# Filler matmuls and intermediate waits on the tensor engine from the last layer's norms through routing to the first expert's gather

A Trainium2 kernel in raw Bass, reviewed for correctness before it was run.

## The reference

~~~python
import numpy as np
import jax
import jax.numpy as jnp
def _softmax(x, axis=-1):
    return jax.nn.softmax(x, axis=axis)
def _gelu(x):
    return jax.nn.gelu(x, approximate=True)
def _silu(x):
    return jax.nn.silu(x)
def _sigmoid(x):
    return jax.nn.sigmoid(x)
def _layernorm(x, axis=-1, eps=1e-05):
    m = jnp.mean(x, axis=axis, keepdims=True)
    v = jnp.var(x, axis=axis, keepdims=True)
    return (x - m) / jnp.sqrt(v + eps)
def _scatter_add(tgt, idx, src, axis=0):
    return tgt.at[idx].add(src)
def _segment_sum(src, seg, n):
    return jax.ops.segment_sum(src, seg, n)
kernel_name = 'mk_xattn_ffn_d2_seqx_r4_72b4b3'
def setup_inputs(seed: int=0):
    np.random.seed(seed)
    _w = jnp.asarray
    def _rec_inputs():
        import jax
        import jax.numpy as jnp
        _rk = jax.random.key(seed)
        x = -0.0002928 + 1 * jax.random.normal(jax.random.fold_in(_rk, 1), (8, 256, 256), jnp.float32)
        _lenS = 256 - jax.random.randint(jax.random.fold_in(_rk, 7), (8,), 0, max(1, 256 // 4) + 1, jnp.int32)
        _lenS2 = 256 - jax.random.randint(jax.random.fold_in(_rk, 8), (8,), 0, max(1, 256 // 4) + 1, jnp.int32)
        _ctx_1024P = jax.random.normal(jax.random.fold_in(_rk, 11), (8, 16, 256), jnp.float32)
        _ctx_1024c = jax.random.dirichlet(jax.random.fold_in(_rk, 511), 0.3 * jnp.ones((16,), jnp.float32), (8, 256))
        _ctx_1024t = jnp.einsum('bsk,bkd->bsd', _ctx_1024c, _ctx_1024P)
        _ctx_1024t = _ctx_1024t * jax.lax.rsqrt(jnp.mean(jnp.square(_ctx_1024t)) + 1e-12) * 0.953939
        ctx_1024 = -1.39393e-06 + 0.999914 * (_ctx_1024t + 0.3 * jax.random.normal(jax.random.fold_in(_rk, 611), (8, 256, 256), jnp.float32))
        fside_Bx16xSxS2_0 = -6.00028e-06 + 0.100001 * jax.random.normal(jax.random.fold_in(_rk, 13), (8, 16, 256, 256), jnp.float32)
        _validS = jnp.arange(256)[None, :] < _lenS[:, None]
        _validS2 = jnp.arange(256)[None, :] < _lenS2[:, None]
        _causal = jnp.tril(jnp.ones((256, 256), dtype=bool))
        mask_Bx1xSxS2_ik1 = jnp.where(jnp.broadcast_to(_validS2[:, None, None, :], (8, 1, 256, 256)), 1, 0).astype(jnp.int32)
        return (x, ctx_1024, fside_Bx16xSxS2_0, mask_Bx1xSxS2_ik1)
    x, ctx_1024, fside_Bx16xSxS2_0, mask_Bx1xSxS2_ik1 = _rec_inputs()
    def _L0_xattn_setup():
        import jax, jax.numpy as jnp
        import numpy as np
        import math
        BS, SEQ, EMBED, HEADS = (2, 512, 256, 16)
        HEAD_DIM = EMBED // HEADS
        key = jax.random.key(seed)
        kq, kk, kv, km, kw, kb = jax.random.split(key, 6)
        q = jax.random.normal(kq, (BS, SEQ, EMBED), dtype=jnp.float32)
        k = jax.random.normal(kk, (BS, SEQ, EMBED), dtype=jnp.float32)
        v = jax.random.normal(kv, (BS, SEQ, EMBED), dtype=jnp.float32)
        padding_mask = jax.random.randint(km, (BS, 1, SEQ, SEQ), 0, 2, dtype=jnp.int32)
        bound = 1.0 / math.sqrt(EMBED)
        W = jax.random.uniform(kw, (EMBED, EMBED), minval=-bound, maxval=bound, dtype=jnp.float32)
        b = jax.random.uniform(kb, (EMBED,), minval=-bound, maxval=bound, dtype=jnp.float32)
        return {'q': q, 'k': k, 'v': v, 'padding_mask': padding_mask, 'W': W, 'b': b}
    _L0_xattn_all = _L0_xattn_setup()
    _L0_xattn_in = {k: v for k, v in _L0_xattn_all.items() if k in ('W', 'b')}
    del _L0_xattn_all
    def _L0_ffn_setup():
        import jax, jax.numpy as jnp
        import numpy as np
        IN_FEATURES = 256
        ACT_BITS = 4
        def _hadamard(size: int) -> np.ndarray:
            h = np.array([[1.0]], dtype=np.float64)
            while h.shape[0] < size:
                h = np.block([[h, h], [h, -h]])
            return (h / np.sqrt(size)).astype(np.float32)
        def _quantize_activations(x, bits=ACT_BITS):
            pos = 2 ** (bits - 1) - 1
            neg = 2 ** (bits - 1)
            scale = jnp.clip(jnp.max(jnp.abs(jax.lax.stop_gradient(x)), axis=-1, keepdims=True), 1e-05) / pos
            q = jnp.clip(jnp.round(x / scale), -neg, pos) * scale
            return x + jax.lax.stop_gradient(q - x)
        def _ternary_quantize_ste(w):
            scale = jnp.clip(jnp.mean(jnp.abs(jax.lax.stop_gradient(w)), axis=1, keepdims=True), 1e-05)
            n = w / scale
            tern = jnp.where(n > 0.5, 1.0, jnp.where(n < -0.5, -1.0, 0.0))
            q = tern * scale
            return w + jax.lax.stop_gradient(q - w)
        key = jax.random.key(seed)
        k1, k2 = jax.random.split(key)
        x = jax.random.normal(k1, (8, 2048, IN_FEATURES), dtype=jnp.float32)
        bound = 1.0 / np.sqrt(IN_FEATURES)
        weight = jax.random.uniform(k2, (256, IN_FEATURES), dtype=jnp.float32, minval=-bound, maxval=bound)
        return {'x': x, 'weight': weight}
    _L0_ffn_all = _L0_ffn_setup()
    _L0_ffn_in = {k: v for k, v in _L0_ffn_all.items() if k in ('weight',)}
    del _L0_ffn_all
    def _L1_xattn_setup():
        import jax, jax.numpy as jnp
        import numpy as np
        import math
        H = 16
        D = 256
        FF = 1024
        DK = D // H
        EPS = 1e-05
        def layer_norm(x, g, b):
            mu = jnp.mean(x, axis=-1, keepdims=True)
            var = jnp.var(x, axis=-1, keepdims=True)
            return (x - mu) * jax.lax.rsqrt(var + EPS) * g + b
        key = jax.random.key(seed)
        ks = jax.random.split(key, 16)
        B, S = (2, 512)
        s = 1.0 / math.sqrt(D)
        return {'x_q': jax.random.normal(ks[0], (B, S, D), jnp.float32), 'x_kv': jax.random.normal(ks[1], (B, S, D), jnp.float32), 'bias': jax.random.normal(ks[2], (B, H, S, S), jnp.float32) * 0.1, 'Wq': jax.random.normal(ks[3], (D, D), jnp.float32) * s, 'Wk': jax.random.normal(ks[4], (D, D), jnp.float32) * s, 'Wv': jax.random.normal(ks[5], (D, D), jnp.float32) * s, 'Wo': jax.random.normal(ks[6], (D, D), jnp.float32) * s, 'W1': jax.random.normal(ks[7], (FF, D), jnp.float32) * s, 'b1': jnp.zeros((FF,), jnp.float32), 'W2': jax.random.normal(ks[8], (D, FF), jnp.float32) * (1.0 / math.sqrt(FF)), 'b2': jnp.zeros((D,), jnp.float32), 'g1': jnp.ones((D,), jnp.float32), 'be1': jnp.zeros((D,), jnp.float32), 'g2': jnp.ones((D,), jnp.float32), 'be2': jnp.zeros((D,), jnp.float32)}
    _L1_xattn_all = _L1_xattn_setup()
    _L1_xattn_in = {k: v for k, v in _L1_xattn_all.items() if k in ('Wq', 'Wk', 'Wv', 'Wo', 'W1', 'b1', 'W2', 'b2', 'g1', 'be1', 'g2', 'be2')}
    del _L1_xattn_all
    def _L1_ffn_setup():
        import jax, jax.numpy as jnp
        import numpy as np
        from math import ceil
        CAPACITY_FACTOR = 2.0
        MIN_CAPACITY = 4
        key = jax.random.key(seed)
        ks = jax.random.split(key, 4)
        B, S, D, Di, E = (4, 512, 256, 1024, 8)
        x = jax.random.normal(ks[0], (B, S, D), dtype=jnp.float32)
        Wr = jax.random.normal(ks[1], (D, E), dtype=jnp.float32) * D ** (-0.5)
        W1 = jax.random.normal(ks[2], (E, D, Di), dtype=jnp.float32) * D ** (-0.5)
        b1 = jnp.zeros((E, Di), dtype=jnp.float32)
        W2 = jax.random.normal(ks[3], (E, Di, D), dtype=jnp.float32) * Di ** (-0.5)
        b2 = jnp.zeros((E, D), dtype=jnp.float32)
        return {'x': x, 'Wr': Wr, 'W1': W1, 'b1': b1, 'W2': W2, 'b2': b2}
    _L1_ffn_all = _L1_ffn_setup()
    _L1_ffn_in = {k: v for k, v in _L1_ffn_all.items() if k in ('Wr', 'W1', 'b1', 'W2', 'b2')}
    del _L1_ffn_all
    return {'x': x, 'ctx_1024': ctx_1024, 'fside_Bx16xSxS2_0': fside_Bx16xSxS2_0, 'mask_Bx1xSxS2_ik1': mask_Bx1xSxS2_ik1, 'L0_xattn_W': _L0_xattn_in['W'], 'L0_xattn_b': _L0_xattn_in['b'], 'L0_ffn_weight': _L0_ffn_in['weight'], 'L1_xattn_Wq': _L1_xattn_in['Wq'], 'L1_xattn_Wk': _L1_xattn_in['Wk'], 'L1_xattn_Wv': _L1_xattn_in['Wv'], 'L1_xattn_Wo': _L1_xattn_in['Wo'], 'L1_xattn_W1': _L1_xattn_in['W1'], 'L1_xattn_b1': _L1_xattn_in['b1'], 'L1_xattn_W2': _L1_xattn_in['W2'], 'L1_xattn_b2': _L1_xattn_in['b2'], 'L1_xattn_g1': _L1_xattn_in['g1'], 'L1_xattn_be1': _L1_xattn_in['be1'], 'L1_xattn_g2': _L1_xattn_in['g2'], 'L1_xattn_be2': _L1_xattn_in['be2'], 'L1_ffn_Wr': _L1_ffn_in['Wr'], 'L1_ffn_W1': _L1_ffn_in['W1'], 'L1_ffn_b1': _L1_ffn_in['b1'], 'L1_ffn_W2': _L1_ffn_in['W2'], 'L1_ffn_b2': _L1_ffn_in['b2']}
def reference(x, ctx_1024, fside_Bx16xSxS2_0, mask_Bx1xSxS2_ik1, L0_xattn_W, L0_xattn_b, L0_ffn_weight, L1_xattn_Wq, L1_xattn_Wk, L1_xattn_Wv, L1_xattn_Wo, L1_xattn_W1, L1_xattn_b1, L1_xattn_W2, L1_xattn_b2, L1_xattn_g1, L1_xattn_be1, L1_xattn_g2, L1_xattn_be2, L1_ffn_Wr, L1_ffn_W1, L1_ffn_b1, L1_ffn_W2, L1_ffn_b2):
    import jax
    import jax.numpy as jnp
    def _L0_xattn_ref(q, k, v, padding_mask, W, b):
        import jax, jax.numpy as jnp
        import numpy as np
        import math
        BS, SEQ, EMBED, HEADS = (2, 512, 256, 16)
        HEAD_DIM = EMBED // HEADS
        bs, seq_len, embed_dim = q.shape
        qr = q.reshape(bs, seq_len, HEADS, HEAD_DIM).transpose(0, 2, 1, 3)
        kr = k.reshape(bs, seq_len, HEADS, HEAD_DIM).transpose(0, 2, 1, 3)
        vr = v.reshape(bs, seq_len, HEADS, HEAD_DIM).transpose(0, 2, 1, 3)
        scale = 1.0 / math.sqrt(HEAD_DIM)
        scores = jnp.einsum('bhqd,bhkd->bhqk', qr, kr) * scale
        scores = jnp.where(padding_mask == 0, jnp.float32(-1000000000.0), scores)
        probs = jax.nn.softmax(scores, axis=-1)
        out = jnp.einsum('bhqk,bhkd->bhqd', probs, vr)
        out = out.transpose(0, 2, 1, 3).reshape(bs, seq_len, embed_dim)
        return out @ W.T + b
    def _L0_ffn_ref(x, weight):
        import jax, jax.numpy as jnp
        import numpy as np
        IN_FEATURES = 256
        ACT_BITS = 4
        def _hadamard(size: int) -> np.ndarray:
            h = np.array([[1.0]], dtype=np.float64)
            while h.shape[0] < size:
                h = np.block([[h, h], [h, -h]])
            return (h / np.sqrt(size)).astype(np.float32)
        def _quantize_activations(x, bits=ACT_BITS):
            pos = 2 ** (bits - 1) - 1
            neg = 2 ** (bits - 1)
            scale = jnp.clip(jnp.max(jnp.abs(jax.lax.stop_gradient(x)), axis=-1, keepdims=True), 1e-05) / pos
            q = jnp.clip(jnp.round(x / scale), -neg, pos) * scale
            return x + jax.lax.stop_gradient(q - x)
        def _ternary_quantize_ste(w):
            scale = jnp.clip(jnp.mean(jnp.abs(jax.lax.stop_gradient(w)), axis=1, keepdims=True), 1e-05)
            n = w / scale
            tern = jnp.where(n > 0.5, 1.0, jnp.where(n < -0.5, -1.0, 0.0))
            q = tern * scale
            return w + jax.lax.stop_gradient(q - w)
        H = jnp.asarray(_hadamard(IN_FEATURES))
        xh = x @ H
        xq = _quantize_activations(xh)
        wq = _ternary_quantize_ste(weight)
        return jnp.einsum('bsi,oi->bso', xq, wq)
    def _L1_xattn_ref(x_q, x_kv, bias, Wq, Wk, Wv, Wo, W1, b1, W2, b2, g1, be1, g2, be2):
        import jax, jax.numpy as jnp
        import numpy as np
        import math
        H = 16
        D = 256
        FF = 1024
        DK = D // H
        EPS = 1e-05
        def layer_norm(x, g, b):
            mu = jnp.mean(x, axis=-1, keepdims=True)
            var = jnp.var(x, axis=-1, keepdims=True)
            return (x - mu) * jax.lax.rsqrt(var + EPS) * g + b
        B, S, _ = x_q.shape
        def split(x):
            return x.reshape(B, -1, H, DK).transpose(0, 2, 1, 3)
        q = split(x_q @ Wq.T)
        k = split(x_kv @ Wk.T)
        v = split(x_kv @ Wv.T)
        scores = jnp.einsum('bhqd,bhkd->bhqk', q, k) / math.sqrt(DK) + bias
        p = jax.nn.softmax(scores, axis=-1)
        o = jnp.einsum('bhqk,bhkd->bhqd', p, v)
        o = o.transpose(0, 2, 1, 3).reshape(B, S, D)
        x = x_q + o @ Wo.T
        h = jax.nn.gelu(layer_norm(x, g1, be1) @ W1.T + b1, approximate=False)
        x = x + h @ W2.T + b2
        return layer_norm(x, g2, be2)
    def _L1_ffn_ref(x, Wr, W1, b1, W2, b2):
        import jax, jax.numpy as jnp
        import numpy as np
        from math import ceil
        CAPACITY_FACTOR = 2.0
        MIN_CAPACITY = 4
        B, S, D = x.shape
        E = Wr.shape[1]
        N = B * S
        k = max(MIN_CAPACITY, ceil(N * CAPACITY_FACTOR / E))
        xt = x.reshape(N, D)
        scores = jax.nn.softmax(xt @ Wr, axis=-1)
        G, idx = jax.lax.top_k(scores.T, k)
        X_in = xt[idx]
        h = jax.nn.gelu(jnp.einsum('ekd,edh->ekh', X_in, W1) + b1[:, None, :], approximate=False)
        X_e = jnp.einsum('ekh,ehd->ekd', h, W2) + b2[:, None, :]
        contrib = (G[..., None] * X_e).reshape(E * k, D)
        out = jnp.zeros((N, D), dtype=x.dtype).at[idx.reshape(-1)].add(contrib)
        return out.reshape(B, S, D)
    x = x + _L0_xattn_ref(_layernorm(x, axis=-1), ctx_1024, ctx_1024, mask_Bx1xSxS2_ik1, L0_xattn_W, L0_xattn_b)
    x = x + _L0_ffn_ref(_layernorm(x, axis=-1), L0_ffn_weight)
    x = x + _L1_xattn_ref(_layernorm(x, axis=-1), ctx_1024, fside_Bx16xSxS2_0, L1_xattn_Wq, L1_xattn_Wk, L1_xattn_Wv, L1_xattn_Wo, L1_xattn_W1, L1_xattn_b1, L1_xattn_W2, L1_xattn_b2, L1_xattn_g1, L1_xattn_be1, L1_xattn_g2, L1_xattn_be2)
    x = x + _L1_ffn_ref(_layernorm(x, axis=-1), L1_ffn_Wr, L1_ffn_W1, L1_ffn_b1, L1_ffn_W2, L1_ffn_b2)
    return x
_drawn_inputs = setup_inputs
def setup_inputs(seed=0):
    import zlib
    import numpy as np
    out = dict(_drawn_inputs(seed))
    spreads = {'L1_xattn_b1': (0.0, 0.273),
     'L1_xattn_b2': (0.0, 0.1),
     'L1_xattn_g1': (1.0, 0.2),
     'L1_xattn_be1': (0.0, 0.1),
     'L1_xattn_g2': (1.0, 0.2),
     'L1_xattn_be2': (0.0, 0.1),
     'L1_ffn_b1': (0.0, 0.549),
     'L1_ffn_b2': (0.0, 0.375)}
    factors = {'fside_Bx16xSxS2_0': 8.0}
    for name, (base, spread) in spreads.items():
        noise = np.random.default_rng([zlib.crc32(name.encode()), seed]).standard_normal(out[name].shape)
        drawn = base * np.exp(spread * noise) if base else spread * noise
        out[name] = jnp.asarray(drawn.astype(out[name].dtype))
    for name, factor in factors.items():
        out[name] = (out[name] * factor).astype(out[name].dtype)
    return out
~~~

## The kernel before

This version passed the check below.

Parts that the change does not touch are left out, as marked.

~~~python
from contextlib import ExitStack
import numpy as np
import concourse.bass as bass
from concourse import mybir
ALU = mybir.AluOpType
ACT = mybir.ActivationFunctionType
AX_X = mybir.AxisListType.X
F32 = mybir.dt.float32
F32R = mybir.dt.float32r
BF16 = mybir.dt.bfloat16
FP16 = mybir.dt.float16
I32 = mybir.dt.int32
U32 = mybir.dt.uint32
P = 128
NB, SEQ, D = 8, 256, 256
H, DK = 16, 16
QT = SEQ // P
DC = D // P
FF = 1024
FC = FF // P
NTILE = NB * QT
E = 8
CAP = max(4, -(-NB * SEQ * 2 // E))
ST = CAP // P
PAIRS = H // 2
UNITS = QT * PAIRS
VW = 3 * DK + 1
EPS = 1e-5
MASKED = -1e30
ROUND = 12582912.0
NBITS = 30
LAG = 2
DIGIT = 3
ROUNDS = NBITS // DIGIT
CANDS = 2 ** DIGIT
GROUP, SLOTS = 4, 4
A, C = "A", "C"
SEGMENTS = ("A0", "A1", "A2", "C0", "A3", "C1", "A4", "C2", "A5", "C3", "A6", "C4", "A7", "C5", "C6", "C7")
PLACE = {(name[0], int(name[1])): g for g, name in enumerate(SEGMENTS)}
ALL_UNITS = len(SEGMENTS) * UNITS
LAST_SLOT = ALL_UNITS + 2 * UNITS
# ... lines 42 to 84 left out
AT = [slots_of(b) for b in range(NB)]
# ... lines 86 to 88 left out
def build(nc, a, out):
    with ExitStack() as ctx:
        def sb(name, shape, dt=F32):
            return ctx.enter_context(nc.sbuf_tensor(name, shape, dt))
        def psum(name, shape=(P, 512), dt=F32):
            return ctx.enter_context(nc.psum_tensor(name, list(shape), dt))
        def sem(name):
            return ctx.enter_context(nc.semaphore(name))
        normed_dram = nc.dram_tensor("normed_dram", [NB * SEQ, D], F32).ap()
        parts_dram = nc.dram_tensor("parts_dram", [2, 2, P, DC, SEQ], F32).ap()
# ... lines 99 to 128 left out
        def lay(name, shape, dt=F32):
            return layer_memory.enter_context(nc.sbuf_tensor(name, shape, dt))
# ... lines 131 to 172 left out
        with ExitStack() as start_memory:
            def start(name, shape):
                return start_memory.enter_context(nc.sbuf_tensor(name, shape, F32))
# ... lines 176 to 262 left out
        S = sems
        def wait_apart(eng, *counts):
            counts = [(x, v if isinstance(v, int) else eng.to_reg(v)) for x, v in counts]
            eng.wait_ge(ld["const"], 16 * N_CONST)
            for x, v in counts:
                wait(eng, x, v)
        def pe_transposes(bank, src, idn, last_sem):
            for c in range(DC):
                for t in range(QT):
# ... lines 272 to 274 left out
            ins.then_inc(last_sem, 1)
        def pe_tokens(bank, actT, weight, t):
            for c in range(DC):
                ins = nc.tensor.matmul(bank[:, t * D:(t + 1) * D], actT[:, c, t * P:(t + 1) * P],
                                       weight[:, c, :], start=(c == 0), stop=(c == DC - 1))
            return ins
        def pe_features(bank, actT, weight, o):
            for c in range(DC):
                ins = nc.tensor.matmul(bank[:, o * SEQ:(o + 1) * SEQ], weight[:, c, o * P:(o + 1) * P],
# ... lines 284 to 322 left out
        def pe_values(pe, U):
# ... lines 324 to 331 left out
            for i, h in enumerate(unit_heads(u)):
                col = h % 8 * VW
                n = 0
                for kb in range(QT):
                    for part in (p_hi, p_lo):
                        ins = nc.tensor.matmul(ps_o[half][:, col:col + VW],
                                               part[:, U % 4, (i * QT + kb) * P:(i * QT + kb + 1) * P],
                                               v_parts[g % 2][:, kb, h, :],
# ... lines 340 to 354 left out
        def pe_rest(pe, t, b):
# ... lines 356 to 387 left out
            if t == at["qi"]:
                pe.wait_ge(S["q_int_ready"], b + 1)
                for c in range(DC):
                    for n in range(QT):
                        ins = nc.tensor.matmul(ps_m0_bf16(c * QT + n), q_int[:, n, c * P:(c + 1) * P],
                                               ident_b[:, :], start=True, stop=True, is_transpose=True)
                ins.then_inc(S["q_int_T"], 1)
            if t == at["tern"]:
# ... lines 396 to 436 left out
        def pe_finish(pe, t, b):
# ... lines 438 to 457 left out
            for hc in range(FC if b < NB - 1 else 0):
                if t == at["f1"][hc]:
                    if hc == 0:
                        pe.wait_ge(S["z_T_copied"], b + 1)
                    if hc == 2:
                        if b == 0:
                            pe.wait_ge(S["v_copied"], 2)
                        elif b < 6:
                            pe.wait_ge(S["logit_ready"], b)
                        else:
                            pe.wait_ge(S["yf_ready"], b)
# ... lines 469 to 472 left out
                    for c in range(DC):
                        ins = nc.tensor.matmul(ps_m[hc // 2 % 2][:, (hc % 2) * SEQ:(hc % 2 + 1) * SEQ],
                                               w_1[:, c, hc * P:(hc + 1) * P], nrmT[:, c, :],
                                               start=(c == 0), stop=(c == DC - 1))
                    if hc % 2 == 1:
                        ins.then_inc(S["f1_out"], 1)
            for n in range(FC if b < NB - 1 else 0):
                if t == at["f2"][n]:
                    if n == 0:
                        pe.wait_ge(S["gelu_done"], b + 1)
                        if b < 4:
                            pe.wait_ge(S["part_l"], part_number(A, b + 4, "q") + 1)
                        if b == 4:
                            pe.wait_ge(S["v_copied"], 7)
                        if b > 5:
                            pe.wait_ge(S["logit_ready"], b)
                    tile, quarter = divmod(n, 4)
                    for hc in (2 * quarter, 2 * quarter + 1):
                        ins = nc.tensor.matmul(ps_m[1][:, tile * D:(tile + 1) * D], hidT[:, hc, tile * P:(tile + 1) * P],
                                               w_2[:, hc, :], start=(hc == 0), stop=(hc == FC - 1))
                    if n == FC - 1:
                        ins.then_inc(S["f2_out"], 1)
            if b == NB - 1:
                pe_last_ffn(pe, t)
            if t == at["xr"]:
                pe.wait_ge(ln_done["R"], b + 1)
                if b < 5:
                    pe.wait_ge(S["v_copied"], b + 3 if b < 4 else 8)
                if b == 5:
                    pe.wait_ge(S["f1_copied"], 4 * 7)
                if b == 6:
                    pe.wait_ge(S["yf_ready"], 7)
                if b == 7:
                    pe.wait_ge(S["logit_ready"], 7)
                pe_transposes(ps_m[1], nrm["R"], ident, S["xr_T"])
            if t == at["logit"]:
                pe.wait_ge(S["xr_T_copied"], b + 1)
                for n in range(QT):
                    for c in range(DC):
                        ins = nc.tensor.matmul(ps_m[1][:, n * E:(n + 1) * E], nrmT_c[:, c, n * P:(n + 1) * P],
                                               w_r[:, c, :], start=(c == 0), stop=(c == DC - 1))
                ins.then_inc(S["logit_out"], 1)
        ps_last = [ps_s[0], ps_s[1], ps_t[0], ps_t[1]]
        def pe_last_ffn(pe, t):
            b = NB - 1
            for n in range(FC // 2):
                if t == AT[b]["f1"][2 * n]:
                    if n == 0:
                        pe.wait_ge(S["z_T_copied"], b + 1)
                        pe.wait_ge(neg_ready, ALL_UNITS)
                        pe.wait_ge(lo_ready, ALL_UNITS)
                    for hc in (2 * n, 2 * n + 1):
                        for c in range(DC):
                            ins = nc.tensor.matmul(ps_last[n][:, (hc % 2) * SEQ:(hc % 2 + 1) * SEQ],
                                                   w_1[:, c, hc * P:(hc + 1) * P], nrmT[:, c, :],
                                                   start=(c == 0), stop=(c == DC - 1))
                    ins.then_inc(S["f1_out"], 1)
            for n in range(FC // 2):
                if t == AT[b]["f2"][n]:
                    pe.wait_ge(S["gelu_done"], b + n + 1)
                    if n == 0:
                        pe.wait_ge(o_copied, ALL_UNITS // 4)
                    for hc in (2 * n, 2 * n + 1):
                        for tile in range(QT):
                            ins = nc.tensor.matmul(ps_o[tile][:, 0:D], hidT[:, hc, tile * P:(tile + 1) * P],
                                                   w_2[:, hc, :], start=(hc == 0), stop=(hc == FC - 1))
                    if n == FC // 2 - 1:
                        ins.then_inc(S["f2_out"], 1)
        def ps_m0_bf16(i):
            return ps_m[0][:, 0:256].bitcast(BF16)[:, i * P:(i + 1) * P]
        def pe_layers(pe):
            for t in range(-UNITS, LAST_SLOT):
                if t == 0:
                    pe_scores(pe, 0)
                    pe_scores(pe, 1)
                if 0 <= t < ALL_UNITS:
                    if t + 2 < ALL_UNITS:
                        pe_scores(pe, t + 2)
                    pe_prob_transposes(pe, t)
                if LAG <= t < ALL_UNITS + LAG:
                    pe_values(pe, t - LAG)
                pe_start(pe, t)
                for b in range(NB):
                    pe_prepare_a(pe, t, b)
                    pe_rest(pe, t, b)
                    pe_prepare_c(pe, t, b)
                    pe_finish(pe, t, b)
        def ve_ln_stats(ve, k, b, src):
            for t in range(QT):
                ins = nc.vector.bn_stats(st6[k][:, t, :], src(t))
            ins.then_inc(ln_bn[k], 1)
            ve.wait_ge(ln_bn[k], b + 1)
            for t in range(QT):
                ins = nc.vector.bn_aggr(mv[k][:, t, :], st6[k][:, t, :])
            ins.then_inc(ln_stats[k], 1)
        nrm_used = {"A": S["qa_T"], "B": S["hb_T"], "C": S["xc_T"], "F": S["z_T"], "G": S["x3_ready"], "R": S["xr_T"]}
        def ve_ln_apply(ve, k, b, src, dst=None):
            dst = nrm[k] if dst is None else dst
            ve.wait_ge(ln_rstd[k], b + 1)
            wait(ve, nrm_used[k], b)
            for t in range(QT):
# ... lines 574 to 578 left out
        def xpair(b):
            return x_all[:, 2 * b:2 * b + 2, :]
        def tokens(bank):
            return bank[:, :].rearrange("p (t d) -> p t d", t=QT)
        def ve_neg_scores(ve, U):
            kind, b, g, u = segment(U)
# ... lines 585 to 597 left out
        def ve_low_part(ve, U):
            wait(ve, pv_done, U - 3)
            ve.wait_ge(hi_ready, U + 1)
            nc.vector.tensor_tensor(p_lo[:, U % 4, :], ps_t[U % 2][:, :], p_hi[:, U % 4, :],
                                    ALU.subtract).then_inc(lo_ready, 1)
        def ve_part_low(ve, n, src, scale):
# ... lines 604 to 620 left out
        def ve_rest(ve, t, b):
# ... lines 622 to 630 left out
            if t == at["quant"][0]:
                step = b * 4
                ve.wait_ge(S["had_out"], b + 1)
                nc.vector.tensor_reduce(q_amax[:, :], tokens(ps_m[0]), AX_X,
                                        ALU.max, apply_absolute_value=True).then_inc(S["q_step"], 1)
                ve.wait_ge(S["q_step"], step + 1)
                nc.vector.tensor_scalar(q_scale[:, :], q_amax[:, :], 1e-5, 1.0 / 7.0,
# ... lines 638 to 675 left out
        def ve_finish(ve, t, b):
# ... lines 677 to 685 left out
            if t == at["y_ffn"]:
# ... lines 687 to 691 left out
                else:
                    for n in range(QT):
                        ins = nc.vector.tensor_tensor(y_of(b)[:, n, :], ps_o[n][:, 0:D], y_of(b)[:, n, :], ALU.add)
                    ins.then_inc(S["yf_ready"], 1)
            if t == at["ln_g"]:
# ... lines 697 to 700 left out
            if t == at["g_scale"] and b == NB - 1:
                ve.wait_ge(S["x3_ready"], b)
                ve.wait_ge(ln_stats["G"], b + 1)
                for n in range(QT):
                    ins = nc.vector.scalar_tensor_tensor(nrm["G"][:, n, :], y_of(b)[:, n, :], mv["G"][:, n, 0:1],
# ... lines 706 to 708 left out
                ve.wait_ge(S["g_added"], b + 1)
                ve.wait_ge(ln_rstd["G"], b + 1)
                for n in range(QT):
                    ins = nc.vector.scalar_tensor_tensor(x_all[:, 2 * b + n, :], nrm["G"][:, n, :], rstd["G"][:, n:n + 1],
                                                         x_all[:, 2 * b + n, :], ALU.mult, ALU.add)
                ins.then_inc(S["x3_ready"], 1)
            if t == at["ln_r"]:
                ve.wait_ge(S["x3_ready"], b + 1)
                ve_ln_stats(ve, "R", b, xtile(b))
            if t == at["ln_r_apply"]:
                wait(ve, S["stored_n"], b * 16)
                ve_ln_apply(ve, "R", b, xtile(b))
            if t == at["logit_copy"]:
                ve.wait_ge(S["logit_out"], b + 1)
                nc.vector.tensor_copy(logits[:, 2 * b:2 * b + 2, :],
                                      ps_m[1][:, 0:QT * E].rearrange("p (t e) -> p t e", t=QT)
                                      ).then_inc(S["logit_ready"], 1)
        def ve_o_inverse(ve, half):
            i = half % 2
# ... lines 728 to 757 left out
        def ac_high_part(ac, U):
            wait(ac, pv_done, U - 3)
            ac.wait_ge(pt_ready, U + 1)
            nc.scalar.activation(p_hi[:, U % 4, :], ps_t[U % 2][:, :], ACT.Copy).then_inc(hi_ready, 1)
        def ac_part_high(ac, n, src, scale):
            wait(ac, S["part_l"], n)
# ... lines 764 to 837 left out
        def ac_o_copy(ac, half):
            i = half % 2
            wait(ac, o_ready, half - 1)
            wait(ac, pv_done, 4 * half + 4)
            nc.scalar.copy(o_raw[:, i, :, :].rearrange("p h v -> p (h v)"), ps_o[i][:, 0:8 * VW]).then_inc(o_copied, 1)
        def ac_layers(ac):
            for t in range(-UNITS, LAST_SLOT):
# ... lines 845 to 860 left out
        def po_rstd(po, k, b):
            po.wait_ge(ln_stats[k], b + 1)
            nc.gpsimd.tensor_scalar(var_eps[k][:, :], mv[k][:, :, 1], EPS, None, ALU.add).then_inc(ln_eps[k], 1)
            po.wait_ge(ln_eps[k], b + 1)
            nc.gpsimd.tensor_tensor(rstd[k][:, :], var_eps[k][:, :], half_neg[:, :], ALU.pow).then_inc(ln_rstd[k], 1)
        def po_split_values(po, k, b, n, step_sem, ready_sem):
            raw = v_raw[k][:, :, :].rearrange("p t (h d) -> p t h d", h=H)
# ... lines 868 to 930 left out
        def po_finish(po, t, b):
# ... lines 932 to 950 left out
            if t == at["x3"] and b < NB - 1:
                po.wait_ge(S["g_added"], b + 1)
                nc.gpsimd.tensor_tensor(xpair(b), xpair(b), nrm["G"][:, :, :], ALU.add).then_inc(S["x3_ready"], 1)
            if t == at["ln_r"]:
                po_rstd(po, "R", b)
        def po_o_normalise(po, half):
# ... lines 957 to 969 left out
            dst = attn[:, qt, i * P:(i + 1) * P].rearrange("p (h d) -> p h d", h=8)
            nc.gpsimd.tensor_tensor(dst, o_sum[:, i, :, :], o_inv[:, i, :, :].to_broadcast([P, 8, DK]),
                                    ALU.mult).then_inc(o_ready, 1)
        def po_layers(po):
# ... lines 974 to 983 left out
        def ve_start(ve, s):
# ... lines 985 to 989 left out
            if s == 0:
                ve.wait_ge(ld["const"], 16 * N_CONST)
                nc.vector.tensor_copy(ident_b[:, :], ident[:, :])
                ve.wait_ge(ld["w_b"], 16)
                step(nc.vector.tensor_reduce(w_b_abs[:, :], w_b[:, :, :], AX_X, ALU.add, apply_absolute_value=True))
                step(nc.vector.tensor_scalar(w_b_scale[:, :], w_b_abs[:, :], 1.0 / D, 1e-5, ALU.mult, ALU.max))
                step(nc.vector.tensor_scalar(w_b_half[:, :, 0], w_b_scale[:, :], 0.5, None, ALU.mult))
# ... lines 997 to 1001 left out
            if s == 2:
                for c in range(DC):
                    step(nc.vector.tensor_copy(w_b_bc[:, c, :], w_b_scale[:, c:c + 1].to_broadcast([P, P])))
                step(nc.vector.tensor_tensor(w_b_tern[:, :, :], w_b_pos[:, :, :], w_b_negv[:, :, :], ALU.subtract))
        N_START = 11
        def pe_start(pe, s):
# ... lines 1008 to 1012 left out
            for c in range(DC):
                ins = nc.tensor.matmul(ps_m[1][:, c * P:(c + 1) * P], w_b_bc[:, c, :], ident[:, :],
                                       start=True, stop=True)
            ins.then_inc(S["wb_T"], 1)
        def ac_start(ac, s):
# ... lines 1018 to 1030 left out
        def po_zero_stack(po):
            nc.gpsimd.memset(q_stack[1][:, :, :, :, :].bitcast(F32), 0.0).then_inc(S["q_zero_1"], 1)
        ps_h = [ps_s[0], ps_s[1], ps_t[0]]
        ps_c = ps_t[1]
        def tok(ap):
            return ap[:, :, :].rearrange("p t e -> p (t e)")
        def every_tile(ap):
            return ap[:, :, :].to_broadcast([P, NTILE, E])
        def every_expert(ap):
            return ap[:, :, :].to_broadcast([P, NTILE, E])
        N_ROUTE = 5 + 1
        def ve_route(ve):
            done = [0]
            def step(ins):
                ins.then_inc(S["rt_step"], 1)
                done[0] += 1
                ve.wait_ge(S["rt_step"], done[0])
            ve.wait_ge(ld["moe_const"], 16 * N_MOE_CONST)
            ve.wait_ge(S["logit_ready"], NB)
            step(nc.vector.tensor_reduce(rt_max[:, :, :], logits[:, :, :], AX_X, ALU.max))
            step(nc.vector.tensor_tensor(rt_shift[:, :, :], logits[:, :, :], every_expert(rt_max), ALU.subtract))
# ... lines 1052 to 1057 left out
        def ve_info(ve, n):
            if n == 0:
                nc.vector.tensor_copy(upper_b[:, :], moe_f32[:, P:2 * P])
            if n == 1:
                tiles = moe_f32[:, 3 * P + ST + 1:3 * P + ST + 1 + NTILE].rearrange("p (t o) -> p t o", o=1)
                nc.vector.tensor_copy(info[:, :, :, 0], tiles.to_broadcast([P, NTILE, E]))
            if n == 2:
                part = moe_f32[:, 3 * P + ST + 1 + NTILE:].rearrange("p (t o) -> p t o", o=1)
                nc.vector.tensor_copy(info[:, :, :, 1], part.to_broadcast([P, NTILE, E]))
            if n == 3:
                nc.vector.tensor_copy(info[:, :, :, 2], score[:, :, :]).then_inc(S["info_step"], 1)
# ... lines 1069 to 1082 left out
        def ac_route(ac):
            ac.wait_ge(S["rt_step"], 2)
            nc.scalar.activation(rt_exp[:, :, :], rt_shift[:, :, :], ACT.Exp).then_inc(S["rt_exp"], 1)
        def ve_threshold(ve):
            half = NTILE // 2
            def search_round(n):
                nc.vector.tensor_tensor(cand[:, :, :].bitcast(I32), cur[:, :, :].bitcast(I32).to_broadcast([P, CANDS, E]),
                                        bits[:, n:n + 1, :].rearrange("p o (k e) -> p (o k) e", k=CANDS),
                                        ALU.bitwise_or).then_inc(S["rank_step"], 1)
                ve.wait_ge(S["rank_step"], n * 4 + 1)
                for t in (0, half):
                    nc.vector.tensor_tensor(flag[:, t:t + half, :, :],
                                            score[:, t:t + half, :].rearrange("p t (o e) -> p t o e", o=1)
                                            .to_broadcast([P, half, CANDS - 1, E]),
                                            cand[:, 1:, :].rearrange("p (o k) e -> p o k e", o=1)
                                            .to_broadcast([P, half, CANDS - 1, E]), ALU.is_ge
                                            ).then_inc(S["flag_ready"], 1)
                nc.vector.tensor_copy(kept[:, 0, :], cand[:, 0, :]).then_inc(S["rank_step"], 1)
                ve_info(ve, n)
                ve.wait_ge(S["rank_count"], n + 1)
                nc.vector.scalar_tensor_tensor(kept[:, 1:, :], ps_m[0][:, 0:(CANDS - 1) * E].rearrange("p (k e) -> p k e", e=E),
                                               float(CAP), cand[:, 1:, :], ALU.is_ge, ALU.mult
                                               ).then_inc(S["rank_step"], 1)
                ve.wait_ge(S["rank_step"], n * 4 + 3)
                nc.vector.tensor_reduce(cur[:, 0, :], kept[:, :, :].rearrange("p k e -> p e k"), AX_X, ALU.max
                                        ).then_inc(S["rank_step"], 1)
                ve.wait_ge(S["rank_step"], n * 4 + 4)
            for n in range(ROUNDS):
                search_round(n)
            ve.wait_ge(S["info_step"], 5)
        def pe_threshold(pe):
            pe.wait_ge(S["rt_step"], N_ROUTE)
            for n in range(ROUNDS):
                for t in range(NTILE):
                    if t % (NTILE // 2) == 0:
                        pe.wait_ge(S["flag_ready"], n * 2 + 1 + t // (NTILE // 2))
                    ins = nc.tensor.matmul(ps_m[0][:, 0:(CANDS - 1) * E], ones_b[:, :],
                                           flag[:, t, :, :].rearrange("p k e -> p (k e)"),
                                           start=(t == 0), stop=(t == NTILE - 1))
                ins.then_inc(S["rank_count"], 1)
        def pe_ranks(flags, last_sem):
            nc.tensor.matmul(ps_m[1][:, 0:P], upper_b[:, :], tok(flags), start=True, stop=False)
            for t in range(NTILE - 1):
                rest = NTILE - 1 - t
                ins = nc.tensor.matmul(ps_m[1][:, (t + 1) * E:P].rearrange("p (t e) -> p t e", e=E), ones_b[:, :],
                                       flags[:, t:t + 1, :].to_broadcast([P, rest, E]),
                                       start=False, stop=(rest == 1))
            ins.then_inc(last_sem, 1)
        def ve_slots(ve):
            n0 = 4 * ROUNDS
            done = [n0]
            def step(ins):
                ins.then_inc(S["rank_step"], 1)
                done[0] += 1
                ve.wait_ge(S["rank_step"], done[0])
            step(nc.vector.tensor_tensor(above[:, :, :], score[:, :, :], every_tile(cur), ALU.is_gt))
            step(nc.vector.tensor_tensor(equal[:, :, :], score[:, :, :], every_tile(cur), ALU.is_equal))
            ve.wait_ge(S["sel_out"], 2)
            step(nc.vector.tensor_reduce(count[:, :], ps_m[0][:, 0:P].rearrange("p (t e) -> p e t", t=NTILE),
                                         AX_X, ALU.add))
            step(nc.vector.tensor_scalar(room[:, 0, :], count[:, :], -1.0, float(CAP), ALU.mult, ALU.add))
            step(nc.vector.tensor_tensor(early[:, :, :], ps_m[1][:, 0:P].rearrange("p (t e) -> p t e", e=E),
                                         every_tile(room), ALU.is_lt))
            step(nc.vector.tensor_tensor(tied[:, :, :], early[:, :, :], equal[:, :, :], ALU.mult))
            step(nc.vector.tensor_tensor(chosen[:, :, :], tied[:, :, :], above[:, :, :], ALU.add))
            ve.wait_ge(S["slot_out"], 1)
            step(nc.vector.scalar_tensor_tensor(slot_1[:, :, :].rearrange("p t e -> p (t e)"), ps_m[1][:, 0:P], 1.0,
                                                tok(chosen), ALU.add, ALU.mult))
            step(nc.vector.tensor_scalar(slot[:, :, :], slot_1[:, :, :], -1.0, None, ALU.add))
            firsts = moe_f32[:, 3 * P:3 * P + ST + 1].rearrange("p (o s) -> p o s", o=1)
            step(nc.vector.tensor_tensor(slot_ge[:, :, :, :].rearrange("p t e s -> p (t e) s"),
                                         slot[:, :, :].rearrange("p t (e o) -> p (t e) o", o=1)
                                         .to_broadcast([P, NTILE * E, ST + 1]),
                                         firsts.to_broadcast([P, NTILE * E, ST + 1]), ALU.is_ge))
            nc.vector.tensor_tensor(in_block[:, :, :, :].rearrange("p t e s -> p (t e) s"),
                                    slot_ge[:, :, :, 0:ST].rearrange("p t e s -> p (t e) s"),
                                    slot_ge[:, :, :, 1:].rearrange("p t e s -> p (t e) s"), ALU.subtract)
            step(nc.vector.tensor_reduce(tok(block_no), slot_ge[:, :, :, 1:ST].rearrange("p t e s -> p (t e) s"),
                                         AX_X, ALU.add))
            nc.vector.scalar_tensor_tensor(tok(place), tok(block_no), -float(P), tok(slot), ALU.mult, ALU.add
                                           ).then_inc(S["slots_ready"], 1)
            ve.wait_ge(S["slots_ready"], 1)
        def pe_slots(pe):
            n0 = 4 * ROUNDS
            pe.wait_ge(S["rank_step"], n0 + 2)
            nc.tensor.matmul(ps_m[0][:, 0:P], ones_b[:, :], tok(above), start=True, stop=True).then_inc(S["sel_out"], 1)
            pe_ranks(equal, S["sel_out"])
            pe.wait_ge(S["rank_step"], n0 + 7)
            pe_ranks(chosen, S["slot_out"])
        def ve_onehot(ve, e):
            wait(ve, S["comp_out"], e)
            nc.vector.tensor_tensor(block_info[:, :, :, :],
                                    in_block[:, :, bass.ds(e, 1), :].rearrange("p t o s -> p t (o s)")
                                    .rearrange("p t (s o) -> p t s o", o=1).to_broadcast([P, NTILE, ST, 5]),
                                    info[:, :, bass.ds(e, 1), :].to_broadcast([P, NTILE, ST, 5]), ALU.mult)
            nc.vector.tensor_tensor(onehot[:, :, :], place[:, :, bass.ds(e, 1)].to_broadcast([P, NTILE, P]),
                                    moe_f32[:, 2 * P:3 * P].rearrange("p (o s) -> p o s", o=1).to_broadcast([P, NTILE, P]),
                                    ALU.is_equal).then_inc(S["onehot_ready"], 1)
        def ve_slot_tokens(ve, e):
            ve.wait_ge(S["comp_out"], e + 1)
            nc.vector.tensor_copy(comp[:, :, :], ps_c[:, 0:ST * 5].rearrange("p (s c) -> p s c", c=5)
                                  ).then_inc(S["comp_copied"], 1)
            ve.wait_ge(S["comp_copied"], e + 1)
            wait(ve, S["scattered"], (e - 3) * 16 * ST)
            nc.vector.scalar_tensor_tensor(idx[e % 4][:, :], comp[:, :, 0], float(P), comp[:, :, 1],
                                           ALU.mult, ALU.add).then_inc(S["idx_ready"], 1)
            nc.vector.tensor_tensor(gate1[:, :], comp[:, :, 2], comp[:, :, 3], ALU.add).then_inc(S["gate_step"], 1)
            ve.wait_ge(S["gate_step"], e + 1)
            nc.vector.tensor_tensor(gate[e % 4][:, :], gate1[:, :], comp[:, :, 4], ALU.add).then_inc(S["gate_ready"], 1)
        def ve_split_tokens(ve, e):
            ve.wait_ge(S["xT_hi"], e + 1)
            for c in range(DC):
                ins = nc.vector.tensor_tensor(xT_l[:, c, :], ps_m[c][:, :], xT_h[:, c, :].bitcast(F32), ALU.subtract)
            ins.then_inc(S["xT_ready"], 1)
# ... lines 1197 to 1204 left out
        def ve_expert(ve, e):
# ... lines 1206 to 1217 left out
            for i in range(2):
                ve.wait_ge(S["w2_out"], 2 * e + i + 1)
                wait(ve, S["y_gated"], 2 * e)
                nc.vector.tensor_tensor(y_e[:, 2 * i:2 * i + 2, :], ps_o[i][:, :].rearrange("p (s d) -> p s d", s=2),
                                        b2e[:, e:e + 1, :].to_broadcast([P, 2, D]), ALU.add
                                        ).then_inc(S["y_added"], 1)
                if i == 0 and e + 1 < E:
# ... lines 1225 to 1232 left out
        def pe_compact(pe, e):
            pe.wait_ge(S["onehot_ready"], e + 1)
            wait(pe, S["comp_copied"], e)
            for t in range(NTILE):
                ins = nc.tensor.matmul(ps_c[:, 0:ST * 5], onehot[:, t, :],
                                       block_info[:, t, :, :].rearrange("p s c -> p (s c)"),
                                       start=(t == 0), stop=(t == NTILE - 1))
            ins.then_inc(S["comp_out"], 1)
        def pe_gathered(pe, e):
            pe.wait_ge(S["gathered"], (e + 1) * 16 * ST)
            wait(pe, S["xT_ready"], e)
            for c in range(DC):
                for st in range(ST):
                    ins = nc.tensor.matmul(ps_m[c][:, st * P:(st + 1) * P], xg[:, st, c * P:(c + 1) * P], ident[:, :],
                                           start=True, stop=True, is_transpose=True)
            ins.then_inc(S["xg_T"], 1)
        def pe_expert(pe, e):
            pe.wait_ge(S["xT_ready"], e + 1)
            pe.wait_ge(S["w1_lo"], e + 1)
            for hc in range(FC):
# ... lines 1253 to 1255 left out
                for c in range(DC):
                    for w, xT in ((w1_h, xT_h), (w1_h, xT_l), (w1_l, xT_h)):
                        ins = nc.tensor.matmul(ps_h[hc % 3][:, :], w[:, c, cols_h], xT[:, c, :],
                                               start=(n == 0), stop=(n == 3 * DC - 1))
                        n += 1
# ... lines 1261 to 1264 left out
            for i in range(2):
# ... lines 1266 to 1268 left out
                for st in (2 * i, 2 * i + 1):
                    n = 0
                    for hc in range(FC):
                        if st == 0:
                            pe.wait_ge(S["hid_ready"], e * FC + hc + 1)
                        for hid, w in ((hid_h, w2_h), (hid_h, w2_l), (hid_l, w2_h)):
                            ins = nc.tensor.matmul(ps_o[i][:, (st % 2) * D:(st % 2 + 1) * D],
                                                   hid[:, hc, st * P:(st + 1) * P], w[:, hc, :],
                                                   start=(n == 0), stop=(n == 3 * FC - 1))
# ... lines 1278 to 1320 left out
        def po_gather(po, e):
            wait_apart(po, (S["idx_ready"], e + 1), (S["xg_T"], e))
            for st in range(ST):
                nc.gpsimd.indirect_dma_start(xg[:, st, :], None, normed_dram,
                                             bass.IndirectOffsetOnAxis(ap=idx[e % 4][:, st:st + 1], axis=0)
                                             ).then_inc(S["gathered"], 16)
        def po_low_w2(po, e):
            for n in range(4):
# ... lines 1329 to 1349 left out
        def _(sp):
# ... lines 1351 to 1407 left out
            def store_x(f):
                sp.wait_ge(S["x3_ready"], f + 1)
                sp.dma_start(out.rearrange("(b t p) d -> b p t d", p=P, t=QT)[f], xpair(f)).then_inc(S["stored_x"], 16)
            def store_normed(f):
# ... lines 1412 to 1470 left out
            for n in range(4):
                sp.dma_start(rows[:, n, :], a["rows"][n:n + 1, :].to_broadcast([P, D])).then_inc(ld["rows"], 16)
            for dst, src in ((w_a, "w_a"), (had, "had"), (w_k, "w_k"), (w_v, "w_v"), (w_q, "w_q")):
                sp.dma_start(dst[:, :, :], a[src]).then_inc(ld["w"], 16)
# ... lines 1475 to 1486 left out
            for t in range(UNITS, LAST_SLOT):
                slot(t)
            sp.wait_ge(S["logit_ready"], NB)
            sp.dma_start(w1e[:, :, :], a["w1e"][0]).then_inc(ld["w1e"], 16)
            sp.dma_start(w2e[:, :, :], a["w2e"][0]).then_inc(ld["w2e"], 16)
            for e in range(E):
                sp.dma_start(b2e[:, e, :], a["b2e"][e:e + 1, :].to_broadcast([P, D])).then_inc(ld["b2e"], 16)
            def next_weights(e):
                sp.wait_ge(S["w1_lo"], e + 1)
                sp.dma_start(w1e[:, :, :], a["w1e"][e + 1]).then_inc(ld["w1e"], 16)
                sp.wait_ge(S["w2_lo"], 4 * e + 4)
                sp.dma_start(w2e[:, :, :], a["w2e"][e + 1]).then_inc(ld["w2e"], 16)
            for e in range(E - 1):
                next_weights(e)
            sp.wait_ge(S["stored_x"], 16 * NB)
            sp.wait_ge(S["stored_n"], 16 * NB)
            sp.wait_ge(S["scattered"], 16 * ST * E)
        @block.tensor
        def _(pe):
            pe.wait_ge(ld["const"], 16 * N_CONST)
            pe_layers(pe)
            pe_threshold(pe)
            pe_slots(pe)
            def first():
                pe_compact(pe, 0)
                pe_compact(pe, 1)
                pe_gathered(pe, 0)
            first()
            for e in range(E):
                pe_expert(pe, e)
        @block.vector
        def _(ve):
            nc.vector.memset(warm[:, 0:1], 0.0).then_inc(S["warm_set"], 1)
            ve_layers(ve)
            ve_route(ve)
            ve_threshold(ve)
            ve_slots(ve)
            ve.wait_ge(ld["b2e"], 16 * E)
            ve_first(ve)
            for e in range(E):
                ve_expert(ve, e)
        @block.scalar
        def _(ac):
            ac.wait_ge(S["warm_set"], 1)
            nc.scalar.activation(warm[:, 1:2], warm[:, 0:1], ACT.Copy)
            ac.wait_ge(ld["const"], 16 * N_CONST)
            ac_layers(ac)
            ac_route(ac)
            ac_first(ac)
            for e in range(E):
                ac_expert(ac, e)
        @block.gpsimd
# ... lines 1539 to 1546 left out
N_CONST, N_WEIGHTS, N_MOE_CONST = 2, 9, 3
K_LOADS, Q_LOADS = 4, 8
def kernel(**inputs):
# ... lines 1550 to 1553 left out
    arrays = {
# ... lines 1555 to 1571 left out
        "bits": np.broadcast_to((np.arange(CANDS)[None, :] << np.arange(NBITS - DIGIT, -1, -DIGIT)[:, None]).astype(np.int32)
                                [None, :, :, None], (P, ROUNDS, CANDS, E)).reshape(P, ROUNDS, CANDS * E),
        "moe_f32": np.concatenate([np.ones((P, P)), np.triu(np.ones((P, P)), 1),
                                   np.broadcast_to(np.arange(P), (P, P)), np.broadcast_to(np.arange(ST + 1) * P, (P, ST + 1)),
# ... lines 1576 to 1579 left out
    a = {k: nc.dram_tensor(f"in_{k}", v.shape, mybir.dt.from_np(v.dtype), kind="ExternalInput").ap() for k, v in arrays.items()}
    out = nc.dram_tensor("out", [NB * SEQ, D], F32, kind="ExternalOutput").ap()
# ... lines 1582 to 1600 left out
~~~

## The change

The tensor engine idles while the vector and GpSimd engines work through the last layer norms, the routing search, the slot assignment and the first token gather, and its clock gate then halves its rate. The change adds `pe_keep_busy`, which issues 512-column bf16 identity matmuls into a PSUM bank that holds nothing live, so the array is still warm when the experts begin. Waits on intermediate semaphore values spread the filler over the idle stretches. No result reads the filler's output.

~~~diff
--- before.py
+++ after.py
@@ -494,8 +494,10 @@
                         ins.then_inc(S["f2_out"], 1)
             if b == NB - 1:
                 pe_last_ffn(pe, t)
             if t == at["xr"]:
+                if b == NB - 1:
+                    pe_last_norms(pe)
                 pe.wait_ge(ln_done["R"], b + 1)
                 if b < 5:
                     pe.wait_ge(S["v_copied"], b + 3 if b < 4 else 8)
                 if b == 5:
@@ -504,8 +506,10 @@
                     pe.wait_ge(S["yf_ready"], 7)
                 if b == 7:
                     pe.wait_ge(S["logit_ready"], 7)
                 pe_transposes(ps_m[1], nrm["R"], ident, S["xr_T"])
+                if b == NB - 1:
+                    pe_keep_busy(ps_t[1], 2)
             if t == at["logit"]:
                 pe.wait_ge(S["xr_T_copied"], b + 1)
                 for n in range(QT):
                     for c in range(DC):
@@ -539,8 +543,23 @@
                     if n == FC // 2 - 1:
                         ins.then_inc(S["f2_out"], 1)
         def ps_m0_bf16(i):
             return ps_m[0][:, 0:256].bitcast(BF16)[:, i * P:(i + 1) * P]
+        def pe_keep_busy(bank, times):
+            for _ in range(times):
+                nc.tensor.matmul(bank[:, :].rearrange("p (o s) -> p o s", s=P), ident_b[:, :],
+                                 ident_b[:, :].rearrange("p (o s) -> p o s", o=1).to_broadcast([P, 512 // P, P]),
+                                 start=True, stop=True)
+        def pe_last_norms(pe):
+            pe_keep_busy(ps_t[1], 3)
+            pe.wait_ge(ln_rstd["G"], NB)
+            pe_keep_busy(ps_t[1], 4)
+            pe.wait_ge(S["x3_ready"], NB)
+            pe_keep_busy(ps_t[1], 4)
+            pe.wait_ge(ln_stats["R"], NB)
+            pe_keep_busy(ps_t[1], 4)
+            pe.wait_ge(ln_rstd["R"], NB)
+            pe_keep_busy(ps_t[1], 2)
         def pe_layers(pe):
             for t in range(-UNITS, LAST_SLOT):
                 if t == 0:
                     pe_scores(pe, 0)
@@ -1110,17 +1129,25 @@
             for n in range(ROUNDS):
                 search_round(n)
             ve.wait_ge(S["info_step"], 5)
         def pe_threshold(pe):
+            pe.wait_ge(S["logit_ready"], NB)
+            pe_keep_busy(ps_t[1], 3)
+            pe.wait_ge(S["rt_step"], 2)
+            pe_keep_busy(ps_t[1], 3)
+            pe.wait_ge(S["rt_step"], 4)
+            pe_keep_busy(ps_t[1], 2)
             pe.wait_ge(S["rt_step"], N_ROUTE)
+            pe_keep_busy(ps_t[1], 2)
             for n in range(ROUNDS):
                 for t in range(NTILE):
                     if t % (NTILE // 2) == 0:
                         pe.wait_ge(S["flag_ready"], n * 2 + 1 + t // (NTILE // 2))
                     ins = nc.tensor.matmul(ps_m[0][:, 0:(CANDS - 1) * E], ones_b[:, :],
                                            flag[:, t, :, :].rearrange("p k e -> p (k e)"),
                                            start=(t == 0), stop=(t == NTILE - 1))
                 ins.then_inc(S["rank_count"], 1)
+                pe_keep_busy(ps_t[1], 6 if n < ROUNDS - 1 else 4)
         def pe_ranks(flags, last_sem):
             nc.tensor.matmul(ps_m[1][:, 0:P], upper_b[:, :], tok(flags), start=True, stop=False)
             for t in range(NTILE - 1):
                 rest = NTILE - 1 - t
@@ -1166,10 +1193,18 @@
             n0 = 4 * ROUNDS
             pe.wait_ge(S["rank_step"], n0 + 2)
             nc.tensor.matmul(ps_m[0][:, 0:P], ones_b[:, :], tok(above), start=True, stop=True).then_inc(S["sel_out"], 1)
             pe_ranks(equal, S["sel_out"])
+            pe_keep_busy(ps_t[1], 6)
             pe.wait_ge(S["rank_step"], n0 + 7)
             pe_ranks(chosen, S["slot_out"])
+            pe_keep_busy(ps_t[1], 2)
+            pe.wait_ge(S["rank_step"], n0 + 9)
+            pe_keep_busy(ps_t[1], 3)
+            pe.wait_ge(S["rank_step"], n0 + 10)
+            pe_keep_busy(ps_t[1], 5)
+            pe.wait_ge(S["slots_ready"], 1)
+            pe_keep_busy(ps_t[1], 10)
         def ve_onehot(ve, e):
             wait(ve, S["comp_out"], e)
             nc.vector.tensor_tensor(block_info[:, :, :, :],
                                     in_block[:, :, bass.ds(e, 1), :].rearrange("p t o s -> p t (o s)")
@@ -1508,10 +1543,16 @@
             pe_threshold(pe)
             pe_slots(pe)
             def first():
                 pe_compact(pe, 0)
+                pe_keep_busy(ps_o[1], 14)
                 pe_compact(pe, 1)
+                pe_keep_busy(ps_o[1], 5)
+                for n in range(1, ST):
+                    pe.wait_ge(S["gathered"], n * 16)
+                    pe_keep_busy(ps_o[1], 6)
                 pe_gathered(pe, 0)
+                pe_keep_busy(ps_o[1], 8)
             first()
             for e in range(E):
                 pe_expert(pe, e)
         @block.vector
~~~

## The check

The check is the build for the chip, then a run in the instruction-level simulator with its race detector on. The run must end, and the outputs must be finite and agree with the reference within bounds. The ways it can end:

A. it passes
B. a data race: two accesses to the same memory (SBUF, PSUM or DRAM) that nothing orders, a PSUM bank conflict among them
C. a semaphore race: a wait that different increments can meet, or an increment or clear that is not ordered with a wait and can change what the wait sees
D. deadlock or hang: instructions wait on each other for ever, whether the build finds the cycle, the simulator stops, or the run times out
E. NaN or inf turns up in an output or on the way
F. wrong values: finite, but they differ from the reference by more than the check allows
G. a read of memory that was never written or still holds another tile's data, or an access out of bounds
H. the build refuses the kernel: no space, an operand or instruction that the hardware rules do not allow, or a check of the builder such as low-precision accumulation
I. the chip stops the program with an error

## The review, before the run

**PSUM bank `ps_t[1]`.** Before the filler it holds prob transposes, then `ps_last[3]` of the last FFN. The PE has already waited `lo_ready, ALL_UNITS`, and `gelu_done, b + n + 1` up to 11 before its last f2 group. Both precede `at["xr"]` for b = 7, so the earlier readers are done. The next owner is `ps_c`, written by `pe_compact` on the same in-order engine with `start=(t == 0)`. Once `ps_c` is live the filler moves to `ps_o[1]`. Safe.

**PSUM bank `ps_o[1]`.** Its last readers are the ACT copy of the attention output (`o_copied, ALL_UNITS // 4` was waited) and the vector add that signals `yf_ready`. The PE has since waited `x3_ready, NB`, which the vector engine raises after that add. The next writer is `pe_expert(0)`, on the same engine, and its groups begin with `start=(n == 0)`. No accumulation group is open in either bank when filler with `start=True` clears its bits. Safe.

**Operands and shape.** The output is [128, 4, 128] fp32, exactly one bank. The moving operand is a step-0 broadcast, as in `pe_ranks`. bf16 inputs into fp32 PSUM are legal. `ident_b` is written once at `s == 0`, and the PE has used it in the layers. Its allocation is not shown. If it came from `lay`, expert tensors could overlay it and the filler would race with their writes. It probably sits beside `ident`, which the expert phase still uses.

**Waits before routing.** `ln_rstd["G"]`, `x3_ready`, `ln_stats["R"]` and `ln_rstd["R"]` each reach 8. All are prerequisites of the `ln_done["R"], b + 1` wait that already stood there, so no cycle is added. `x3_ready` has 7 increments from GpSimd and 1 from the vector engine. The last one waits for the first seven, and 8 is the full total.

**Routing counts.** `rt_step` values 2 and 4 lie below `N_ROUTE` = 6. `rank_step` is 40 after ten rounds. `ve_slots` raises it to 47 at `chosen`, 48 at `slot_1`, 49 at `slot`, 50 at `slot_ge` and 51 at `block_no`. The new waits at 49 and 50 are therefore reached, and `slot_out`, which the vector engine needs first, is issued before them. `slots_ready` reaches 1. These increments come from one engine that waits after each step, so each threshold has one meaning.

**Gather waits, the least trusted place.** `first()` now contains:

`for n in range(1, ST): pe.wait_ge(S["gathered"], n * 16)`

ST = 512 / 128 = 4, so the thresholds are 16, 32 and 48. `po_gather` issues four `indirect_dma_start(...).then_inc(S["gathered"], 16)` calls on this one semaphore, with no wait between them. All four can be in flight together.

The Trainium skill's DMA page ("DMA: Bandwidth & Descriptors") says a DMA's 16 is made of completions from separate engines, that DMAs on one queue are not ordered, and that a shared semaphore can reach a threshold through a mixture of transfers. So 16 can be met by any one of the four gathers, or by part of several. The same holds for 32 and 48.

The old code waited only for `(e + 1) * 16 * ST`. That is the whole of an expert's gathers, and the next expert's gathers are held behind `xg_T`, so that wait is exact. Other DMA waits in view also take totals: `16 * N_CONST`, `16 * E`, `16 * NB`, `16 * ST * E`.

No data depends on the partial waits: `pe_gathered` still waits for 64 before reading `xg`. Values would be right. A detector that judges the semaphore itself can still reject a wait that several unordered increments satisfy.

**Numerics.** The filler feeds no reader, and results keep the same operations and order. No deadlock: `pe_compact(0)`, which lets the gather begin, comes before these waits.

Chances: A 29%, B 6%, C 58%, D 2%, E 1%, F 1%, G 1%, H 1%, I 1%.

Forecast: C.

## The result

The version failed with a semaphore race.

~~~text
SemaphoreRace: PE (I-7166) waits for semaphore $238 gathered >= 16, which can be met by Pool (I-15911) (incremented it to 16) and also by Pool (I-15920) (incremented it to 64): on hardware the wait may pass after either.
~~~

## The repair

A later version passed the same check. Against the failing version:

~~~diff
--- before.py
+++ after.py
@@ -1540,22 +1540,21 @@
         def _(pe):
             pe.wait_ge(ld["const"], 16 * N_CONST)
             pe_layers(pe)
             pe_threshold(pe)
             pe_slots(pe)
             def first():
                 pe_compact(pe, 0)
                 pe_keep_busy(ps_o[1], 14)
                 pe_compact(pe, 1)
-                pe_keep_busy(ps_o[1], 5)
-                for n in range(1, ST):
-                    pe.wait_ge(S["gathered"], n * 16)
-                    pe_keep_busy(ps_o[1], 6)
+                pe_keep_busy(ps_o[1], 12)
+                pe.wait_ge(S["w1_lo"], 1)
+                pe_keep_busy(ps_o[1], 22)
                 pe_gathered(pe, 0)
                 pe_keep_busy(ps_o[1], 8)
             first()
             for e in range(E):
                 pe_expert(pe, e)
         @block.vector
         def _(ve):
             nc.vector.memset(warm[:, 0:1], 0.0).then_inc(S["warm_set"], 1)
             ve_layers(ve)
~~~

## Why

The fault is in the new loop in `first()`:

`for n in range(1, ST):`
`pe.wait_ge(S["gathered"], n * 16)`

CAP is max(4, 8·256·2/8) = 512, so ST = 512/128 = 4 and the loop waits for 16, 32 and 48. `po_gather` issues four `indirect_dma_start` calls per expert. Each ends in `.then_inc(S["gathered"], 16)`, all on the same semaphore, and nothing waits between them. Its only waits are `wait_apart(po, (S["idx_ready"], e + 1), (S["xg_T"], e))`, before the first call. For expert 0 all four gathers can be in flight together.

In the simulated run one gather took the count to 16 and another took it to 64. Since 4 · 16 = 64, both belong to expert 0: expert 1's gathers are held behind `xg_T`, which the tensor engine raises only with the last transpose of `pe_gathered(pe, 0)`. No wait orders the gather that finished last after the one that finished first. To the detector the last could have landed first and met the threshold of 16. That is what the tool says: `gathered >= 16` "can be met by Pool (I-15911) (incremented it to 16) and also by Pool (I-15920) (incremented it to 64)". The waits for 32 and 48 have the same form. The report names only the wait for 16.

The wait in `pe_gathered`, `(e + 1) * 16 * ST`, is not at fault. It needs all four gathers of the expert, and no later gather can have started.

The repair deletes the loop, and with it every partial wait on `gathered`. That cures this race rather than hiding it: no remaining wait on the tensor engine tries to tell one gather from another, and `pe_gathered` still takes the whole 64 before it reads `xg`. The filler is paced instead by `pe.wait_ge(S["w1_lo"], 1)`. `pe_expert(0)` already waits for the same value and still does, so the value is only waited for earlier. The passing run shows that this neither deadlocks nor is ambiguous; the lines that raise `w1_lo` are not printed.

The filler counts have nothing to do with the race. Between `pe_compact(pe, 1)` and the transposes they go from 5 + 3·6 = 23 to 12 + 22 = 34. All the other filler and waits of the change, on `ln_rstd`, `x3_ready`, `ln_stats`, `logit_ready`, `rt_step`, `rank_step` and `slots_ready`, stay as they were in the version that passed, so they were sound for this check.

A repair that keeps the gather pacing could give each of the four gathers its own semaphore (not run). The evidence does not settle whether the waits for 32 and 48 would be reported by themselves, nor whether the new pacing keeps the array as busy as the loop was meant to.

## On a chip

The ambiguity is real on a chip: the Trainium skill's DMA page says that DMAs in flight on one semaphore can fill each other's count, so the wait for 16 may pass before any particular gather has landed. By the code it would do little harm here, because only filler stands between the partial waits and `pe_gathered`, which waits for the full 64 before reading `xg`; at most the filler would run at another time. No run on a chip is shown.

## The review in hindsight

The review was right on the letter and the line. The deciding step was to count what can be in flight: four calls on `S["gathered"]` "with no wait between them", against thresholds of 16, 32 and 48. It then separated the two questions, finding the values safe through the wait for 64 and the semaphore itself ambiguous.

One supporting remark was wrong. "Other DMA waits in view also take totals" overlooks `wait(ve, S["stored_n"], b * 16)` and `wait(ve, S["scattered"], (e - 3) * 16 * ST)`, which wait for running counts in a version that passed. A partial count is therefore not in itself a race. What matters is whether an increment that the wait does not mean to count can land before one that it does, which is the test the review applied to `gathered`.

The claim that each routing threshold "has one meaning" was also wider than the printed code for `rt_step`, since part of `ve_route` is left out. The passing version, which keeps those waits, settles it.

## What to carry to other kernels

When a change adds a wait on an intermediate value of a semaphore that DMAs raise, list the DMAs that can be in flight on it at that moment. If there is more than one, the value does not say which has finished; wait for the group's total with the next group held back. Check waits that exist only for pacing in the same way, because the race detector can reject an ambiguous one even when no data depends on it.
